# A change to a kernel

A Trainium2 kernel in raw Bass. Each change is traced through the code before it is run; then its result is given, and at the end why.

## The kernel

This version passes the check below. Parts that the changes do not touch are left out, as marked.

~~~python
from contextlib import ExitStack
import concourse.bass as bass
from concourse import mybir
from concourse.alu_op_type import AluOpType as ALU
ACT = mybir.ActivationFunctionType
F32 = mybir.dt.float32
BF16 = mybir.dt.bfloat16
I32 = mybir.dt.int32
AX = mybir.AxisListType.X
DVE_ENGINE = mybir.EngineType.DVE
def ceil_div(a, b):
    return -(-a // b)
def build(nc, x, src, dst, edge_type, edge_weight, mean_w, mean_b, msg_w, msg_b, embed, w_ih, w_hh,
          b_ih, b_hh, att_w, att, out):
    P = 128
    NODES, D = x.shape
    (EDGES,) = src.shape
    BLOCKS = ceil_div(NODES, P)
    LAST = NODES - (BLOCKS - 1) * P
    NPAD = BLOCKS * P
    CHUNKS = ceil_div(EDGES, P)
    EPAD = CHUNKS * P
    TAIL = EPAD - EDGES
    RING = 16
    HALF = RING // 2
    ITERS = ceil_div(CHUNKS + BLOCKS - 1, RING)
    STEPS = ITERS * RING
    CT = ceil_div(CHUNKS, P)
    CREST = CHUNKS - (CT - 1) * P
    KT = ceil_div(STEPS, P)
    KW = KT * P
    TYPES = embed.shape[0]
    ROW = D + TYPES
    NOBODY = 1 << 20
    EPS = 1e-5
    HEADS = att.shape[1]
    C = att.shape[2] // 2
# ... lines 38 to 44 stand in the diff
    ROUNDS3 = ceil_div(GATHER_COLS, RING)
# ... lines 46 to 52 stand in the diff
    MROW = D + 1
    Q = 4
    GROUPS = STEPS // Q
    PIECE = LNG // 2
    PIECES = ceil_div(BLOCKS, PIECE)
    OUTSIDE = 200.0
    QW = 256
    NQ = ceil_div(NPAD, QW)
    NATT = ceil_div(BLOCKS, 3)
# ... lines 62 to 68 stand in the diff
            return ctx.enter_context(nc.sbuf_tensor(name, shape, dt))
        def sem(name):
            return ctx.enter_context(nc.semaphore(name))
        def dram(name, shape, dt=F32):
            return nc.dram_tensor(name, shape, dt).ap()
        dst_pad = dram("dst_pad", (EPAD,), I32)
        src_pad = dram("src_pad", (EPAD,), I32)
        type_pad = dram("type_pad", (EPAD,), I32)
        weight_pad = dram("weight_pad", (EPAD,), F32)
        tables = [dram(f"table{n}", (NPAD, D)) for n in range(2)]
# ... lines 79 to 84 left out
        X = sb("X", [P, BLOCKS, D])
# ... lines 86 to 88 left out
        msg = big[:, NPAD:2 * NPAD]
        H = sb("H", [P, BLOCKS, D])
# ... lines 91 to 93 left out
        type_step = sb("type_step", [P, KW])
# ... lines 95 to 97 left out
        iota_k = sb("iota_k", [P, KW])
        pidx = sb("pidx", [P, 1])
        minus_p = sb("minus_p", [P, 1])
        kcol = sb("kcol", [P, KT])
# ... lines 102 to 107 left out
        first_dst = sb("first_dst", [P, CT], I32)
        prev_dst = sb("prev_dst", [P, CT], I32)
        fb_i = sb("fb_i", [P, CT], I32)
        pb_i = sb("pb_i", [P, CT], I32)
        fb = sb("fb", [P, CT])
        pb = sb("pb", [P, CT])
        adv = sb("adv", [P, CT])
        adv_sum = sb("adv_sum", [P, CT])
        one13 = sb("one13", [P, BLOCKS])
        start_step = sb("start_step", [P, CT])
        pad_start = sb("pad_start", [P, 1])
        vw = sb("vw", [P, CT, 2], BF16)
        chunk_idx = sb("chunk_idx", [P, KT], I32)
        blk = sb("blk", [P, KT])
        neg_base = sb("neg_base", [P, KT])
        brow = sb("brow", [1, KW])
        off_row = sb("off_row", [1, KW], I32)
        stats = sb("stats", [P, BLOCKS, 6])
        mv = sb("mv", [P, BLOCKS, 2])
        ve = sb("ve", [P, BLOCKS])
        sd = sb("sd", [P, BLOCKS])
# ... lines 129 to 132 left out
        vw_before = types_at[:, :, :].rearrange("p b t -> p (b t)")[:, 0:CT].bitcast(BF16).rearrange("p (t a) -> p t a", a=2)
# ... lines 134 to 142 left out
        before = sb("before", [P, BLOCKS])
# ... lines 144 to 148 left out
        w_mean = sb("w_mean", [P, 2, D])
        b_mean = sb("b_mean", [P, D])
        w_raw = msg[:, 0:8 * D].rearrange("p (g f) -> p g f", g=8)
        wT = sb("wT", [P, 8, D])
        emb = sb("emb", [TYPES, D])
        emb_b = sb("emb_b", [TYPES, D])
# ... lines 155 to 162 left out
        row_ends = type_step[:, 8 * P + 2 * BLOCKS * HEADS:8 * P + (2 * BLOCKS + 4) * HEADS]
        rowT = type_step[0:HEADS, 0:8 * P].rearrange("h (a p) -> h a p", a=8)
        carry = type_step[:, 8 * P + (2 * BLOCKS + 4) * HEADS:8 * P + (2 * BLOCKS + 6) * HEADS]
        sumsN = type_step[:, 8 * P:8 * P + BLOCKS * HEADS].rearrange("p (b h) -> p b h", h=HEADS)
        ratio = type_step[:, 8 * P + BLOCKS * HEADS:8 * P + 2 * BLOCKS * HEADS].rearrange("p (b h) -> p b h", h=HEADS)
        PS = ctx.enter_context(nc.psum_tensor("PS", [P, 8, 512], F32))
# ... lines 169 to 248 left out
        gathered3 = [sem(f"gathered3_{q}") for q in range(RING // G3)]
        ring_cleared = sem("ring_cleared")
        src3_loaded = sem("src3_loaded")
        low_made = sem("low_made")
        low_turned = sem("low_turned")
        low_ready = sem("low_ready")
        low_stored = sem("low_stored")
        lows_loaded = [sem(f"lows_loaded{n}") for n in range(2)]
# ... lines 257 to 263 stand in the diff
        picked_logits = sem("picked_logits")
        all_logits = sem("all_logits")
        ends_turn = sem("ends_turn")
        turned3 = sem("turned3")
        carry_row = sem("carry_row")
        exp_in = sem("exp_in")
        exp_out = sem("exp_out")
        sums_ready = sem("sums_ready")
        sums_written = sem("sums_written")
        sums_back = [sem(f"sums_back{n}") for n in range(FINAL)]
# ... lines 274 to 278 left out
        HWv = acc[:, 0:BLOCKS * ROW3].rearrange("p (b r) -> p b r", r=ROW3)
        al = hT[:, 0:CHUNKS * HEADS]
        al3 = al.rearrange("p (j h) -> p j h", h=HEADS)
        aj = H[:, :, :].rearrange("p b f -> p (b f)")[:, 0:CHUNKS * HEADS]
        aj3 = aj.rearrange("p (j h) -> p j h", h=HEADS)
        mx = msg[:, 0:CHUNKS * HEADS]
        mx3 = mx.rearrange("p (j h) -> p j h", h=HEADS)
        flat_ring = ring[:, :, :].rearrange("p a b -> p (a b)")
        flat_hot = onehot[:, :, :].rearrange("p a b -> p (a b)")
        dst3 = flat_ring[:, 0:CHUNKS].bitcast(I32)
        prev3 = flat_hot[:, 0:CHUNKS].bitcast(I32)
        not_start = w_step[:, 0:CHUNKS]
        start_low = dst_rel[:, 0:CHUNKS]
        src3 = src_idx[:, 0:CHUNKS]
        AN = CHUNKS * HEADS
# ... lines 294 to 307 stand in the diff
        picked = flat_ring[:, 0:2 * Q * MROW].rearrange("p (s r) -> p s r", r=MROW)
        sums_out = flat_ring[:, 2 * Q * MROW:(2 * Q + COPIES) * MROW].rearrange("p (s r) -> p s r", r=MROW)
        in_block = type_step
        acc_m = acc[:, 0:BLOCKS * MROW].rearrange("p (b r) -> p b r", r=MROW)
        pieces = [msg[:, n * COPIES * PIECE * MROW:(n + 1) * COPIES * PIECE * MROW] for n in range(2)]
        meanT = onehot[:, :, :].rearrange("p a b -> p (a b)")[:, 0:2 * LNG * P].rearrange("p (n k) -> p n k", n=2)
        rows3_bf = hT[:, 0:3 * KW // 2].bitcast(BF16).rearrange("p (a k) -> p a k", a=3)
        src_high = hT[:, 3 * KW // 2:5 * KW // 2].bitcast(I32)
        src_low = hT[:, 5 * KW // 2:7 * KW // 2].bitcast(I32)
        marks = big[:, 0:CT * P].bitcast(BF16).rearrange("p (t k) -> p t k", k=2 * P)
        ones_bf = big[:, CT * P:CT * P + P // 2].bitcast(BF16)
# ... lines 319 to 326 left out
        def _(sp):
            sp.wait_ge(consts_set, 1)
            for n, (full, pad, tail) in enumerate(((dst_pad, dst, pad_i), (src_pad, src, pad_z), (type_pad, edge_type, pad_z),
# ... lines 330 to 333 left out
                if n == 0:
                    sp.wait_ge(ring_cleared, 1)
                    sp.dma_start(raw3[0:P - 1, 0:CHUNKS], src[0:(P - 1) * CHUNKS].rearrange("(p j) -> p j", p=P - 1)
                                 ).then_inc(src3_loaded, 16)
                    sp.dma_start(raw3[P - 1:P, 0:CHUNKS - TAIL], src[(P - 1) * CHUNKS:EDGES].rearrange("(p j) -> p j", p=1)
# ... lines 339 to 343 left out
            sp.dma_start(b_mean[:, :], mean_b.rearrange("(a o) -> a o", a=1).broadcast_to([P, D])
                         ).then_inc(w_loaded, 16)
            sp.dma_start(w3[:, 0:D], att_w).then_inc(w_loaded, 16)
            sp.dma_start(emb[:, :], embed).then_inc(w_loaded, 16)
            sp.dma_start(emb_b[:, :], msg_b.rearrange("(a o) -> a o", a=1).broadcast_to([TYPES, D])).then_inc(w_loaded, 16)
            with nc.allow_non_contiguous_dma("a few columns of biases"):
# ... lines 350 to 371 left out
            for n in range(COPIES):
                half = (NPAD + P) // 2 * MROW
                for v in range(2):
                    sp.wait_ge(summed, (2 * n + v + 1) * (STEPS // (2 * COPIES + 3)))
                    sp.dma_start(back[n].rearrange("k r -> (k r)")[v * half:(v + 1) * half].rearrange("(p m) -> p m", p=P),
                                 msg[:, 0:half // P]).then_inc(backs_zeroed, 16)
# ... lines 378 to 385 left out
            def load_rows3(i, q):
                sp.dma_start(rows3[:, q * Q:(q + 1) * Q, :],
                             edge_rows[bass.ds(i * RING + q * Q, Q), :, :].rearrange("k a e -> a k e")
# ... lines 389 to 391 left out
            with sp.Fori(0, ITERS - 1) as i:
# ... lines 393 to 419 left out
            sp.dma_start(src3[:, 0:CHUNKS], src_pad.rearrange("(p j) -> p j", p=P)).then_inc(last_loaded, 16)
            sp.wait_ge(att_stored, NATT)
            sp.dma_start(logit_table.rearrange("(b p) h -> p b h", p=P), HWv[:, :, D:ROW3]).then_inc(logits_written, 16)
            def load_lows(i, m):
                sp.dma_start(lows[:, m % 2, :, :], low_rows[bass.ds(i * COLS3 + m * 2 * G3, 2 * G3), :].unsqueeze(0)
                             ).then_inc(lows_loaded[m % 2], 16)
            def low_round(i, first):
                for m in range(first, COLS3 // (2 * G3)):
                    sp.wait_ge(low_spread, i * GROUPS3 + 2 * (m - 1))
# ... lines 429 to 432 left out
            with sp.Fori(1, IT3) as i:
# ... lines 434 to 438 left out
            for n in range(FINAL):
# ... lines 440 to 443 left out
            sp.wait_ge(out_written, 16 * (FINAL + 1))
        @block.gpsimd
        def _(pool):
# ... lines 447 to 451 left out
            pool.iota(iota_k[:, :], pattern=[[1, KW]], base=0, channel_multiplier=0,
                      allow_small_or_imprecise_dtypes=True)
            pool.iota(pidx[:, :], pattern=[[0, 1]], base=0, channel_multiplier=1, allow_small_or_imprecise_dtypes=True)
            pool.iota(kcol[:, :], pattern=[[P, KT]], base=0, channel_multiplier=1,
# ... lines 456 to 459 left out
            with nc.allow_non_contiguous_dma("one number of each chunk"):
                for full, at, off in ((first_dst, 0, 0), (prev_dst, 1, P - 1)):
                    body, tail = P * P, (CT - 1) * P * P
# ... lines 463 to 465 left out
                    pool.dma_start(full[:, 1:CT - 1], dst[body + lead:tail + lead].rearrange("(t p e) -> p t e", p=P, e=P)[:, :, 0]
                                   ).then_inc(ends_loaded, 16)
                    pool.dma_start(full[0:CREST - 1, CT - 1:CT],
# ... lines 469 to 471 left out
                    pool.dma_start(full[CREST - 1:CREST, CT - 1:CT], dst[z:z + 1].rearrange("(p e) -> p e", p=1)
# ... lines 473 to 475 left out
            def gather_rows(n, pad):
                view = pad.rearrange("(c e) -> c e", e=P)
                dest = rows[n] if n == 3 else rows_i[n]
                for t in range(KT):
                    pool.indirect_dma_start(dest[:, t * P:(t + 1) * P], None, view,
                                            bass.IndirectOffsetOnAxis(ap=chunk_idx[:, t:t + 1], axis=0)
# ... lines 482 to 484 left out
            def edge_gathers(turn):
                pool.wait_ge(table_written, 16 * NLN * (turn + 1))
                with pool.Fori(0, ITERS) as i:
                    for h in range(2):
                        pool.wait_ge(staged, i * 2 + (2 * ITERS * turn + h + 1))
                        pool.sem_inc(pool_passed, 1)
                        for u in range(h * HALF, (h + 1) * HALF):
                            pool.indirect_dma_start(ring[:, u, 0:D], None, tables[turn],
                                                    bass.IndirectOffsetOnAxis(ap=idx_stage[:, u:u + 1], axis=0)
# ... lines 494 to 498 left out
            def scatter(q):
                for s in range(Q):
                    u = q * Q + s
                    pool.indirect_dma_start(back[u % COPIES], bass.IndirectOffsetOnAxis(ap=idx_stage[:, u:u + 1], axis=0),
                                            sums_out[:, u % COPIES, :], None, compute_op=ALU.add
                                            ).then_inc(scattered[u % COPIES], 16)
            with pool.Fori(0, ITERS) as i:
# ... lines 506 to 513 left out
            for b in range(BLOCKS):
                pool.indirect_dma_start(start_logits, bass.IndirectOffsetOnAxis(ap=begin_i[:, b:b + 1], axis=0),
                                        HWv[:, b, D + HEADS:ROW3], None, bounds_check=EPAD - 1, oob_is_err=False
# ... lines 517 to 519 left out
            pool.indirect_dma_start(first_logits[:, :], None, logit_table,
                                    bass.IndirectOffsetOnAxis(ap=first3[:, 0:1], axis=0)).then_inc(first_back, 16)
            def gather_round(i, columns):
                for q in range(ceil_div(columns, G3)):
                    pool.wait_ge(staged3, i * (RING // G3) + (q + 1))
                    pool.sem_inc(pool_passed, 1)
                    for u in range(q * G3, min(columns, (q + 1) * G3)):
                        pool.indirect_dma_start(stage3[:, u, :], None, logit_table,
                                                bass.IndirectOffsetOnAxis(ap=idx_stage[:, u:u + 1], axis=0)
                                                ).then_inc(gathered3[q], 16)
            with pool.Fori(0, ROUNDS3 - 1) as i:
                gather_round(i, RING)
            gather_round(ROUNDS3 - 1, TAIL3)
            pool.wait_ge(sums_written, 16)
            for b in range(BLOCKS):
                pool.indirect_dma_start(sumsN[:, b, :], None, sums_dram,
                                        bass.IndirectOffsetOnAxis(ap=end_i[:, b:b + 1], axis=0),
                                        bounds_check=EPAD - 1, oob_is_err=False).then_inc(sums_back[b // FB], 16)
        @block.scalar
        def _(act):
# ... lines 540 to 543 left out
            def normalize(n, g):
# ... lines 545 to 547 left out
                for b in range(g * LNG, min(BLOCKS, (g + 1) * LNG)):
                    ins = act.activation(H[:, b, :], X[:, b, :], ACT.Relu, bias=nmr[:, b:b + 1], scale=rstd[:, b:b + 1])
# ... lines 550 to 556 left out
            def store_h(n):
                for q in range(ceil_div(BLOCKS, 4)):
                    w = min(4, BLOCKS - 4 * q) * P
                    act.wait_ge(h_turned, ceil_div(BLOCKS, 4) * (n - 1) + q + 1)
                    act.activation(hT[:, q * 512:q * 512 + w], PS[:, q % 8, 0:w], ACT.Copy).then_inc(h_stored, 1)
            def edge_stages(turn):
                def stage(i, h):
                    act.activation(idx_stage[:, h * HALF:(h + 1) * HALF], src_idx[:, bass.ds(i * RING + h * HALF, HALF)],
# ... lines 565 to 567 left out
                with act.Fori(0, ITERS - 1) as i:
# ... lines 569 to 583 left out
            turned_out(2, type_step, 3)
# ... lines 585 to 594 left out
            def weigh(i, q):
                act.wait_ge(rows_picked, i * GI + (q + 1))
                for s in range(Q):
                    act.activation(picked[:, (q % 2) * Q + s, 0:D], PS[:, 2 + q % 2, s * P:(s + 1) * P], ACT.Copy,
                                   scale=w_step[:, bass.ds(i * RING + (q * Q + s), 1)])
                act.activation(picked[:, (q % 2) * Q:(q % 2 + 1) * Q, D], in_block[:, bass.ds(i * RING + q * Q, Q)], ACT.Copy
                               ).then_inc(rows_weighted, 1)
            def take(i, q):
                act.wait_ge(equals_summed, i * GI + (q + 1))
                act.wait_ge(places_ready, i * GI + (q + 1))
                for s in range(0, Q, 2):
                    u = q * Q + s
                    for v in (u, u + 1):
                        if not (isinstance(i, int) and i == 0 and v < COPIES):
# ... lines 609 to 619 left out
            with act.Fori(1, ITERS) as i:
# ... lines 621 to 623 left out
            for g in range(NLN):
                b0, b1 = g * LNG, min(BLOCKS, (g + 1) * LNG)
                act.wait_ge(counts_ready, g + 1)
                for b in range(b0, b1):
                    ins = act.activation(acc_m[:, b, 0:D], acc_m[:, b, 0:D], ACT.Copy, scale=rcount[:, b:b + 1])
# ... lines 629 to 641 left out
            for q in range(ceil_div(BLOCKS, 4)):
# ... lines 643 to 645 left out
            for q in range(ceil_div(NPAD, 512)):
                w = min(512, NPAD - 512 * q)
                act.wait_ge(msg_summed, q + 1)
                act.activation(msg[:, q * 512:q * 512 + w], PS[:, q % 2, 0:w], ACT.Copy).then_inc(msg_stored, 1)
            for q in range(NQ):
# ... lines 651 to 655 left out
                act.activation(gate[:, q % 2, 0, 0:w], PS[:, pr, 0:w], ACT.Sigmoid, bias=brz[:, 0:1]).then_inc(rz_ready, 1)
                act.activation(gate[:, q % 2, 1, 0:w], PS[:, pr, QW:QW + w], ACT.Sigmoid, bias=brz[:, 1:2]).then_inc(rz_ready, 1)
                act.wait_ge(n_summed, q + 1)
                act.activation(gate[:, q % 2, 2, 0:w], gate[:, q % 2, 3, 0:w], ACT.Tanh, bias=bcol[:, 2:3]).then_inc(n_ready, 1)
            layer_norm(3)
            store_h(3)
            for q in range(ceil_div(BLOCKS, 3)):
                k = min(3, BLOCKS - 3 * q)
                act.wait_ge(att_summed, q + 1)
                ins = act.activation(HWv[:, 3 * q:3 * q + k, :].rearrange("p b r -> p (b r)"), PS[:, q % 8, 0:k * ROW3], ACT.Copy)
                ins.then_inc(att_stored, 1)
            act.wait_ge(last_loaded, 80)
            def quarter(i, q):
                if isinstance(i, int) and i >= ROUNDS3 - 1:
                    return min(G3, max(0, TAIL3 - q * G3)) if i == ROUNDS3 - 1 else 0
                return G3
            def stage3_in(i, q):
                k = quarter(i, q)
                if k:
                    act.activation(idx_stage[:, q * G3:q * G3 + k], src3[:, bass.ds(i * RING + (ONEHOT_COLS + q * G3), k)],
                                   ACT.Copy).then_inc(staged3, 1)
            def stage3_out(i, q):
                k = quarter(i, q)
                if k:
                    act.wait_ge(gathered3[q], i * (16 * G3) + 16 * k)
                    act.activation(al3[:, bass.ds(i * RING + (ONEHOT_COLS + q * G3), k), :],
                                   stage3[:, q * G3:q * G3 + k, 0:HEADS], ACT.Copy).then_inc(all_logits, 1)
# ... lines 683 to 700 stand in the diff
                stage3_in(0, q)
# ... lines 702 to 709 stand in the diff
            act.activation(al[:, 0:AN], al[:, 0:AN], ACT.Exp).then_inc(exp_out, 1)
            act.wait_ge(exp_in, 3)
            act.activation(rowT[:, 5, :], rowT[:, 5, :], ACT.Exp).then_inc(exp_out, 1)
        @block.tensor
        def _(pe):
            pe.wait_ge(adv_ready, 1)
            pe.matmul(PS[:, 0, 0:CT], tri[:, :], adv[:, :], start=True, stop=False)
            pe.matmul(PS[:, 0, 0:CT], ones[:, :], adv_sum[:, :], start=False, stop=True).then_inc(adv_summed, 1)
            pe.wait_ge(low_made, 1)
            for t in range(KT):
# ... lines 720 to 722 left out
            for k in range(KT):
# ... lines 724 to 728 left out
            for k in range(KT):
# ... lines 730 to 736 left out
            def turn_rows(n):
                if n < 3:
                    pe.wait_ge(rows_ready[n], 1)
                else:
                    pe.wait_ge(rows_gathered[3], 16 * KT)
                if n >= 2:
                    pe.wait_ge(rows_stored, n - 1)
                for t in range(KT):
# ... lines 745 to 750 left out
            def turn_h(n):
                for q in range(ceil_div(BLOCKS, 4)):
                    if q >= 8:
                        pe.wait_ge(h_stored, ceil_div(BLOCKS, 4) * (n - 1) + q - 7)
# ... lines 755 to 759 left out
                pe.wait_ge(h_stored, ceil_div(BLOCKS, 4) * n)
            def edge_sums(turn):
                with pe.Fori(0, ITERS) as i:
                    for h in range(2):
                        pe.wait_ge(hot_ready, i * 2 + (2 * ITERS * turn + h + 1))
                        for u in range(h * HALF, (h + 1) * HALF):
# ... lines 766 to 769 left out
                            else:
                                pe.matmul(slot(u, D), ring[:, u, 0:D], onehot[:, u, :], start=True, stop=True
# ... lines 772 to 785 left out
            def spread_group(i, q):
                pe.wait_ge(rows3_loaded[q], i * 16 + 16)
                if not (isinstance(i, int) and i == 0 and q == 0):
# ... lines 789 to 792 left out
            def pick_rows(i, q, at):
                pe.wait_ge(picks_ready, i * GI + (q + 1))
                for s in range(Q):
                    ins = pe.matmul(PS[:, 2 + q % 2, s * P:(s + 1) * P], dstT[:, (q % 2) * Q + s, :],
                                    h_flat[:, bass.ds(at[q * Q + s], D)], start=True, stop=True)
                ins.then_inc(rows_picked, 1)
            def sum_equals(i, q):
                pe.wait_ge(rows_weighted, i * GI + (q + 1))
                pe.wait_ge(same_ready, i * GI + (q + 1))
                if not (isinstance(i, int) and i == 0 and q < 2):
# ... lines 803 to 807 left out
            def back_round(i, first, last):
                _, at = nc.values_load_multi_w_load_instructions(
                    off_row[0:1, bass.ds(i * RING, RING)], engines=[mybir.EngineType.PE], min_val=0,
                    max_val=(BLOCKS - 1) * D,
                    skip_runtime_bounds_check_because="the blocks are clamped where the offsets are made")
                for q in range(GI):
                    if q or not first:
                        sum_equals(i if q else i - 1, (q - 1) % GI)
                    if q < GI - 1 or not last:
# ... lines 817 to 820 left out
            with pe.Fori(1, ITERS - 1) as i:
# ... lines 822 to 832 left out
            def turn_means(g):
# ... lines 834 to 836 left out
                for j, b in enumerate(range(g * LNG, min(BLOCKS, (g + 1) * LNG))):
                    ins = pe.transpose(PS[:, 2 * (g % 2) + j // 4, (j % 4) * P:(j % 4 + 1) * P], acc_m[:, b, 0:D], ident[:, :])
# ... lines 839 to 854 left out
            for q in range(ceil_div(BLOCKS, 4)):
# ... lines 856 to 861 left out
            pe.wait_ge(types_stored, ceil_div(BLOCKS, 4))
            for q in range(ceil_div(NPAD, 512)):
# ... lines 864 to 869 left out
            pe.wait_ge(msg_stored, ceil_div(NPAD, 512))
# ... lines 871 to 878 left out
            for q in range(NQ):
# ... lines 880 to 884 left out
                m, hh = msg[:, q * QW:q * QW + w], hT[:, q * QW:q * QW + w]
# ... lines 886 to 895 left out
            for q in range(ceil_div(BLOCKS, 3)):
                k = min(3, BLOCKS - 3 * q)
                if q >= 8:
                    pe.wait_ge(att_stored, q - 7)
                for j in range(k):
                    b = 3 * q + j
                    ins = pe.matmul(PS[:, q % 8, j * ROW3:(j + 1) * ROW3], hT[:, b * P:(b + 1) * P], w3[:, :],
                                    start=True, stop=True)
                ins.then_inc(att_summed, 1)
# ... lines 905 to 932 stand in the diff
            pick_round(IT3 - 1, True)
            pe.wait_ge(ends_turn, 1)
            pe.transpose(PS[0:HEADS, 0, 0:P], row_ends[:, 0:HEADS], ident[:, :])
            pe.transpose(PS[0:HEADS, 0, P:2 * P], row_ends[:, HEADS:2 * HEADS], ident[:, :]).then_inc(turned3, 1)
            pe.wait_ge(carry_row, 1)
            pe.transpose(PS[:, 1, 0:HEADS], rowT[:, 2, :], ident[0:HEADS, 0:HEADS]).then_inc(turned3, 1)
# ... lines 939 to 943 left out
        def _(dve):
            steps_of_dve = [0]
            def link(ins):
                steps_of_dve[0] += 1
                ins.then_inc(dve_done, 1)
                dve.wait_ge(dve_done, steps_of_dve[0])
# ... lines 950 to 952 left out
            dve.tensor_scalar(minus_p[:, :], pidx[:, :], -1.0, None, ALU.mult)
            dve.memset(one13[:, :], 1.0)
            dve.memset(vw[:, :, :], 1.0)
            dve.tensor_scalar(ident[:, :], iota_k[:, 0:P], pidx[:, 0:1], None, ALU.is_equal)
            dve.tensor_scalar(tri[:, :], iota_k[:, 0:P], pidx[:, 0:1], None, ALU.is_ge)
            link(dve.tensor_scalar(pad_start[:, :], pidx[:, :], float(CREST), 1.0e6, ALU.is_ge, ALU.mult))
            dve.wait_ge(ends_loaded, 128)
            dve.tensor_scalar(dump[:, :], pidx[:, :], float(NPAD), None, ALU.add)
            dve.tensor_scalar(pick[:, 0, :], ones[0:3, :], pidx[0:3, 0:1], 2.0, ALU.mult, ALU.is_equal)
            dve.tensor_scalar(pick[:, 1, :], ones[0:3, :], pidx[0:3, 0:1], 2.0, ALU.mult, ALU.is_lt)
            shift = P.bit_length() - 1
            dve.tensor_scalar(fb_i[:, :], first_dst[:, :], shift, None, ALU.arith_shift_right)
            link(dve.tensor_scalar(pb_i[:, :], prev_dst[:, :], shift, None, ALU.arith_shift_right))
            dve.tensor_copy(fb[:, :], fb_i[:, :])
            link(dve.tensor_copy(pb[:, :], pb_i[:, :]))
            link(dve.scalar_tensor_tensor(out=adv[:, :], in0=fb[:, :], scalar=-1.0, in1=pb[:, :], op0=ALU.add, op1=ALU.subtract))
            dve.tensor_copy(vw[:, :, 1], adv[:, :])
            link(dve.tensor_tensor_scan(adv_sum[:, :], one13[:, 0:CT], adv[:, :], 0.0, ALU.mult, ALU.add))
            dve.tensor_tensor(adv_sum[:, :], adv_sum[:, :], adv[:, :], ALU.subtract).then_inc(adv_ready, 1)
            dve.wait_ge(adv_ready, 1)
            dve.tensor_copy(vw_before[:, :, 1], adv_sum[:, :])
# ... lines 974 to 980 stand in the diff
            link(dve.tensor_tensor(start_step[:, CT - 1:CT], start_step[:, CT - 1:CT], pad_start[:, :], ALU.add))
            dve.memset(ones_bf, 1.0)
            for t in range(CT):
                w = min(2 * P, KW - t * P)
                ins = dve.tensor_scalar(marks[:, t, 0:w], iota_k[:, t * P:t * P + w], start_step[:, t:t + 1], None, ALU.is_ge)
            ins.then_inc(steps_marked, 1)
            dve.wait_ge(steps_summed, 1)
            pairs = PS[:, 1, 0:2 * KT].rearrange("p (k a) -> p k a", a=2)
            dve.tensor_scalar(chunk_idx[:, :], pairs[:, :, 0], -1.0, None, ALU.add).then_inc(chunks_known, 1)
            link(dve.tensor_tensor(blk[:, :], pairs[:, :, 1], kcol[:, :], ALU.add))
            dve.tensor_scalar(neg_base[:, :], blk[:, :], -float(P), None, ALU.mult)
            link(dve.tensor_tensor(brow[:, :], PS[0:1, 2:6, :].rearrange("p a b -> p (a b)")[:, 0:KW], iota_k[0:1, :], ALU.add))
            link(dve.tensor_scalar(brow[:, :], brow[:, :], float(BLOCKS - 1), 0.0, ALU.min, ALU.max))
            dve.tensor_scalar(off_row[:, :], brow[:, :], float(ROW), None, ALU.mult).then_inc(chunks_known, 1)
            dve.wait_ge(chunks_known, 2)
            dve.memset(msg, 0.0).then_inc(zeros_ready, 1)
# ... lines 997 to 1007 left out
            def scales(n, g):
# ... lines 1009 to 1011 left out
                dve.scalar_tensor_tensor(out=nmr[:, b0:b1], in0=mv[:, b0:b1, 0], scalar=-1.0,
                                         in1=rstd[:, b0:b1], op0=ALU.mult, op1=ALU.mult).then_inc(ln_scale, 1)
# ... lines 1014 to 1023 left out
            dve.wait_ge(rows_gathered[0], 16 * KT)
            for t in range(KT):
# ... lines 1026 to 1028 left out
            dve.wait_ge(rows_gathered[2], 16 * KT)
            dve.wait_ge(rows_gathered[1], 16 * KT)
            dve.tensor_scalar(src_high, rows_i[1], -P, None, ALU.bitwise_and)
            link(dve.tensor_scalar(src_low, rows_i[1], P - 1, None, ALU.bitwise_and))
# ... lines 1033 to 1035 left out
            dve.tensor_scalar(rows[2], rows_i[2], 0.0, float(TYPES - 1), ALU.max, ALU.min).then_inc(rows_ready[2], 1)
            dve.wait_ge(rows_turned, 3)
            link(dve.memset(acc[:, :], 0.0))
            def edge_adds(turn):
                width = (ROW, D)[turn]
                def hots(i, h):
                    k = bass.ds(i * RING + h * HALF, HALF)
                    us = slice(h * HALF, (h + 1) * HALF)
                    lane = iota_k[:, 0:P].unsqueeze(1).broadcast_to([P, HALF, P])
                    rel = dst_rel[:, k].unsqueeze(2).broadcast_to([P, HALF, P])
                    ins = dve.tensor_tensor(onehot[:, us, :], lane, rel, ALU.is_equal)
                    if turn == 0:
                        kinds = iota_k[:, 0:TYPES].unsqueeze(1).broadcast_to([P, HALF, TYPES])
                        kind = type_step[:, k].unsqueeze(2).broadcast_to([P, HALF, TYPES])
                        ins = dve.tensor_tensor(ring[:, us, D:ROW], kinds, kind, ALU.is_equal)
                    ins.then_inc(hot_ready, 1)
                def adds(i, h, at):
                    for s in range(HALF):
# ... lines 1054 to 1057 left out
                        a = acc[:, bass.ds(at[u], width)]
                        dve.tensor_tensor(a, a, slot(u, width), ALU.add).then_inc(added, 1)
                def body(i, more):
                    _, at = nc.values_load_multi_w_load_instructions(
                        off_row[0:1, bass.ds(i * RING, RING)], engines=[DVE_ENGINE], min_val=0,
# ... lines 1063 to 1066 left out
                    if more:
# ... lines 1068 to 1070 left out
                with dve.Fori(0, ITERS - 1) as i:
# ... lines 1072 to 1078 left out
            dve.tensor_scalar(off_row[:, :], brow[:, :], float(D), None, ALU.mult).then_inc(places_scaled, 1)
            acc_r = acc[:, :].rearrange("p (b r) -> p b r", r=ROW)
            layer_norm(1, lambda bs: dve.tensor_tensor(X[:, bs, :], X[:, bs, :], acc_r[:, bs, 0:D], ALU.add))
            link(dve.tensor_scalar(in_block[:, :], dst_rel[:, :], float(P), None, ALU.is_lt))
            link(dve.scalar_tensor_tensor(out=in_block[:, :], in0=dst_rel[:, :], scalar=0.0, in1=in_block[:, :],
                                          op0=ALU.is_ge, op1=ALU.mult))
            GI = RING // Q
            def mark(i, q):
                gs = slice((q % 2) * Q, (q % 2 + 1) * Q)
                k = bass.ds(i * RING + q * Q, Q)
# ... lines 1089 to 1091 left out
                dve.tensor_scalar(dstT[:, gs, :], quad(0), pidx[:, 0:1], None, ALU.is_equal).then_inc(picks_ready, 1)
                dve.tensor_tensor(same[:, gs, :], quad(1), src_idx[:, k].unsqueeze(2).broadcast_to([P, Q, P]), ALU.is_equal
                                  ).then_inc(same_raw, 1)
                dve.tensor_scalar(src_less[:, q * Q:(q + 1) * Q], src_idx[:, k], dump[:, 0:1], None, ALU.subtract
                                  ).then_inc(less_ready, 1)
                dve.wait_ge(same_raw, done)
                dve.tensor_tensor(same[:, gs, :], same[:, gs, :], tri[:, :].unsqueeze(1).broadcast_to([P, Q, P]), ALU.mult
# ... lines 1099 to 1103 left out
                dve.scalar_tensor_tensor(out=last_src[:, q * Q:(q + 1) * Q], in0=equals[:, q * Q:(q + 1) * Q], scalar=1.0,
                                         in1=src_less[:, q * Q:(q + 1) * Q], op0=ALU.is_equal, op1=ALU.mult
                                         ).then_inc(void_marked, 1)
                dve.wait_ge(void_marked, done)
                for s in range(Q):
                    u = q * Q + s
                    if not (isinstance(i, int) and i == 0):
# ... lines 1111 to 1115 left out
            with dve.Fori(1, ITERS) as i:
                for q in range(GI):
                    mark(i, q)
            dve.tensor_copy(types_at[:, :, :], acc_r[:, :, D:ROW])
            dve.tensor_reduce(degree[:, :], acc_r[:, :, D:ROW], AX, ALU.add).then_inc(degree_ready, 1)
            dve.tensor_tensor(X[:, :, :], X[:, :, :], b_mean[:, :].unsqueeze(1).broadcast_to([P, BLOCKS, D]), ALU.add
# ... lines 1122 to 1125 left out
            link(dve.tensor_tensor_scan(before[:, :], one13[:, :], total[:, :], 0.0, ALU.mult, ALU.add))
            link(dve.tensor_tensor(before[:, :], before[:, :], total[:, :], ALU.subtract))
            dve.tensor_scalar(empty[:, :], degree[:, :], 0.0, float(NOBODY), ALU.is_equal, ALU.mult)
            link(dve.tensor_tensor(upto[:, :], before[:, :], PS[:, 0, 0:BLOCKS], ALU.add))
            link(dve.tensor_tensor(upto[:, :], upto[:, :], empty[:, :], ALU.add))
            dve.tensor_tensor(begin_i[:, :], upto[:, :], degree[:, :], ALU.subtract)
# ... lines 1132 to 1136 left out
            dve.tensor_copy(w3[:, D:ROW3], PS[:, 4, 0:HA]).then_inc(w3_ready, 1)
# ... lines 1138 to 1146 left out
            for g in range(NLN):
# ... lines 1148 to 1157 left out
                link(dve.tensor_scalar(rcount[:, b0:b1], acc_m[:, b0:b1, D], 1.0, None, ALU.max))
# ... lines 1159 to 1163 left out
            scales(2, NLN - 1)
            link(dve.memset(acc[:, 0:NPAD], 0.0))
            dve.wait_ge(h_stored, 2 * ceil_div(BLOCKS, 4))
            edge_adds(1)
            dve.memset(sumsN[:, :, :], 0.0)
            dve.wait_ge(last_loaded, 80)
            link(dve.tensor_tensor(not_start, dst3, prev3, ALU.is_equal))
# ... lines 1171 to 1177 stand in the diff
                dve.wait_ge(gru_turned, q + 1)
                dve.tensor_tensor(X[:, 2 * q:2 * q + k, :].rearrange("p b f -> p (b f)"),
                                  X[:, 2 * q:2 * q + k, :].rearrange("p b f -> p (b f)"), PS[:, q % 2, 0:k * P], ALU.add
                                  ).then_inc(gru_added, 1)
            for q in range(NQ):
                w = min(QW, NPAD - QW * q)
                pr = 2 + 2 * (q % 2)
                r, z, n, t = (gate[:, q % 2, a, 0:w] for a in range(4))
# ... lines 1186 to 1188 left out
                link(dve.scalar_tensor_tensor(out=t, in0=PS[:, pr + 1, QW:QW + w], scalar=bcol[:, 5:6], in1=r,
                                              op0=ALU.add, op1=ALU.mult))
                dve.tensor_tensor(t, t, PS[:, pr + 1, 0:w], ALU.add).then_inc(n_summed, 1)
                if q >= 1:
                    gru_add(q - 1)
                dve.wait_ge(n_ready, q + 1)
                link(dve.tensor_tensor(t, hT[:, q * QW:q * QW + w], n, ALU.subtract))
                link(dve.tensor_tensor(t, t, z, ALU.mult))
                dve.tensor_tensor(t, t, n, ALU.add).then_inc(gru_ready, 1)
            gru_add(NQ - 1)
# ... lines 1199 to 1240 stand in the diff
            dve.wait_ge(first_back, 16)
            dve.wait_ge(filled_back, 16)
            for h in range(HEADS):
                ins = dve.tensor_tensor_scan(aj3[:, :, h], not_start, aj3[:, :, h], first_logits[:, HEADS + h:HEADS + h + 1],
                                             ALU.mult, ALU.add)
            link(ins)
            dve.wait_ge(all_logits, (ROUNDS3 - 1) * (RING // G3) + ceil_div(TAIL3, G3))
            a = al[:, 0:AN]
            link(dve.tensor_tensor(a, a, aj, ALU.add))
            link(dve.scalar_tensor_tensor(out=a, in0=a, scalar=0.2, in1=a, op0=ALU.mult, op1=ALU.max))
            for h in range(HEADS):
                ins = dve.tensor_tensor_scan(mx3[:, :, h], start_low, al3[:, 0:CHUNKS, h], -BIG, ALU.add, ALU.max)
# ... lines 1253 to 1256 left out
            dve.tensor_copy(carry[:, 0:1], pidx[:, :]).then_inc(ends_turn, 1)
# ... lines 1258 to 1264 left out
            for h in range(HEADS):
                ins = dve.tensor_tensor_scan(mx3[:, :, h], start_low, al3[:, 0:CHUNKS, h], carry[:, h:h + 1], ALU.add, ALU.max)
            link(ins)
            link(dve.tensor_tensor(aj[:, HEADS:AN], mx[:, 0:AN - HEADS], mx[:, HEADS:AN], ALU.subtract))
            link(dve.tensor_tensor(aj[:, 0:HEADS], carry[:, 0:HEADS], mx[:, 0:HEADS], ALU.subtract))
            dve.tensor_tensor(aj3, aj3, start_low.unsqueeze(2).broadcast_to([P, CHUNKS, HEADS]), ALU.add).then_inc(exp_in, 1)
            dve.tensor_tensor(a, a, mx, ALU.subtract).then_inc(exp_in, 1)
            link(dve.tensor_tensor(rowT[:, 5, :], rowT[:, 2, :], rowT[:, 3, :], ALU.subtract))
            dve.tensor_tensor(rowT[:, 5, :], rowT[:, 5, :], rowT[:, 1, :], ALU.add).then_inc(exp_in, 1)
            dve.wait_ge(exp_out, 3)
            for h in range(HEADS):
                ins = dve.tensor_tensor_scan(mx3[:, :, h], aj3[:, :, h], al3[:, 0:CHUNKS, h], 0.0, ALU.mult, ALU.add)
# ... lines 1277 to 1281 left out
            link(dve.tensor_tensor_scan(rowT[:, 6, :], rowT[:, 5, :], rowT[:, 4, :], 0.0, ALU.mult, ALU.add))
# ... lines 1283 to 1285 left out
            for h in range(HEADS):
                ins = dve.tensor_tensor_scan(mx3[:, :, h], aj3[:, :, h], al3[:, 0:CHUNKS, h], carry[:, HEADS + h:HEADS + h + 1],
                                             ALU.mult, ALU.add)
            ins.then_inc(sums_ready, 1)
            for n in range(FINAL):
# ... lines 1291 to 1294 left out
                link(dve.tensor_tensor(ratio[:, bs, :], ratio[:, bs, :], sumsN[:, bs, :], ALU.mult))
                values = HWv[:, bs, 0:D].rearrange("p b (h c) -> p b h c", h=HEADS)
                link(dve.tensor_tensor(values, values, ratio[:, bs, :].unsqueeze(3).broadcast_to([P, FB, HEADS, C]), ALU.mult))
                dve.tensor_tensor(X[:, bs, :], X[:, bs, :], HWv[:, bs, 0:D], ALU.add).then_inc(out_ready, 1)
# ... lines 1299 to 1315 left out
~~~

## The check

Each version is built for the chip and then run in the instruction-level simulator with its race detector on. The run must end, and the outputs must be finite and agree with the reference within bounds. A version can fail by a data race, a semaphore race, a deadlock, NaN or inf, wrong values, a read of memory that it has not written, or a refusal by the build. The simulator fills memory that was never written with NaN and refuses most reads of bytes that still belong to an earlier tile.

## Change 1, to the kernel above

~~~diff
--- before.py
+++ after.py
@@ -38,7 +38,7 @@
     HA = 2 * HEADS
     ROW3 = D + HA
     BIG = 1.0e38
-    IT3 = 32
+    IT3 = 35
     COLS3 = 2 * RING
     ONEHOT_COLS = IT3 * COLS3
     GATHER_COLS = CHUNKS - ONEHOT_COLS
@@ -46,7 +46,9 @@
     TAIL3 = GATHER_COLS - (ROUNDS3 - 1) * RING
     G3 = 4
     GROUPS3 = COLS3 // G3
-    HB = HEADS * BLOCKS
+    LOWS = 2 * P
+    HIGHS = ceil_div(BLOCKS, 2)
+    HM = HEADS * HIGHS
     LNG = 6
     NLN = ceil_div(BLOCKS, LNG)
     COPIES = 8
@@ -62,7 +64,7 @@
     FINAL = 7
     FB = BLOCKS // FINAL
     WL = 16 * (11 + 2 * HEADS)
-    assert D == P and BLOCKS % FINAL == 0 and KT == CT and ROUNDS3 - 2 <= IT3 and TAIL3 > 0
+    assert D == P and BLOCKS % FINAL == 0 and KT == CT and ROUNDS3 < IT3 and TAIL3 > 0
     ctx = ExitStack()
     with ctx:
         def sb(name, shape, dt=F32):
@@ -257,7 +259,7 @@
         parts3_ready = sem("parts3_ready")
         low_spread = sem("low_spread")
         low_apart = sem("low_apart")
-        low_hot = sem("low_hot")
+        low_hot = [sem(f"low_hot{v}") for v in range(2)]
         high_hot = sem("high_hot")
         picked3 = sem("picked3")
         multiplied3 = sem("multiplied3")
@@ -294,14 +296,19 @@
         raw3 = flat_ring[:, 0:KW].bitcast(I32)
         low_i = flat_hot[:, 0:KW].bitcast(I32)
         lowT = flat_hot[:, 0:KW // 2].bitcast(BF16)
-        products = msg[:, 0:4 * G3 * HB].rearrange("p (n s m) -> p n s m", n=2, m=HB)
-        highs = msg[:, 4 * G3 * HB:4 * G3 * (HB + BLOCKS)].rearrange("p (n s b) -> p n s b", n=2, b=BLOCKS)
-        at3 = 4 * G3 * (HB + BLOCKS)
-        apart = msg[:, at3:at3 + G3 * P].bitcast(BF16).rearrange("p (n k) -> p n k", n=2)
-        low_hots = msg[:, at3 + G3 * P:at3 + 2 * G3 * P].bitcast(BF16).rearrange("p (n k) -> p n k", n=2)
-        lows = msg[0:1, at3 + 2 * G3 * P:at3 + 4 * G3 * P].bitcast(BF16).rearrange("p (n s e) -> p n s e", n=2, e=P)
-        parts3 = msg[:, at3 + 4 * G3 * P:at3 + 4 * G3 * P + 3 * HB // 2].bitcast(BF16).rearrange("p (a m) -> p a m", a=3)
-        left3 = products[:, 0, 0, :]
+        B3 = 2 * G3
+        taken = [0]
+        def part_of_msg(columns):
+            taken[0] += columns
+            return msg[:, taken[0] - columns:taken[0]]
+        products = part_of_msg(2 * B3 * HM).rearrange("p (n s m) -> p n s m", n=2, m=HM)
+        highs = part_of_msg(2 * B3 * HIGHS).rearrange("p (n s b) -> p n s b", n=2, b=HIGHS)
+        apart = part_of_msg(2 * G3 * P).bitcast(BF16).rearrange("p (n k) -> p n k", n=4)
+        low_hots = [part_of_msg(2 * G3 * P).bitcast(BF16).rearrange("p (n k) -> p n k", n=4) for v in range(2)]
+        lows = type_step[0:1, 0:B3 * P].bitcast(BF16).rearrange("p (n s e) -> p n s e", n=2, e=P)
+        parts3 = part_of_msg(3 * HM).bitcast(BF16).rearrange("p (a v m) -> p a v m", a=3, v=2)
+        left3 = products[:, 0, 0:2, :]
+        spread_bank = (0, 1, 6, 7)
         ones_row = flat_ring[0:1, KW:KW + P // 2].bitcast(BF16)
         dstT = onehot[:, 0:2 * Q, :]
         same = onehot[:, 2 * Q:4 * Q, :]
@@ -683,18 +690,23 @@
             def low_hots3(i, g):
                 n = i * GROUPS3 + g
                 act.wait_ge(low_spread, n + 1)
-                act.activation(apart[:, g % 2, :], PS[:, g % 2, :], ACT.Abs, bias=minus_p[:, 0:1]).then_inc(low_apart, 1)
+                if not (isinstance(i, int) and i == 0 and g < 4):
+                    act.wait_ge(low_hot[1], n - 3)
+                act.activation(apart[:, g % 4, :], PS[:, spread_bank[g % 4], :], ACT.Abs, bias=minus_p[:, 0:1]
+                               ).then_inc(low_apart, 1)
                 act.wait_ge(low_apart, n + 1)
-                if not (isinstance(i, int) and i == 0 and g < 2):
-                    act.wait_ge(picked3, n - 1)
-                act.activation(low_hots[:, g % 2, :], apart[:, g % 2, :], ACT.Relu, bias=1.0, scale=-1.0).then_inc(low_hot, 1)
-            def logit_round(i):
+                if not (isinstance(i, int) and i == 0 and g < 4):
+                    act.wait_ge(picked3, n - 3)
+                act.activation(low_hots[0][:, g % 4, :], apart[:, g % 4, :], ACT.Relu, bias=1.0, scale=-1.0
+                               ).then_inc(low_hot[0], 1)
+            def logit_round(i, gathers=True):
                 for q in range(RING // G3):
                     if not isinstance(i, int) or i < IT3:
                         low_hots3(i, 2 * q)
                         low_hots3(i, 2 * q + 1)
-                    stage3_out(i, q)
-                    if not isinstance(i, int) or quarter(i + 1, q):
+                    if gathers:
+                        stage3_out(i, q)
+                    if gathers and quarter(i + 1 if isinstance(i, int) else i, q):
                         act.wait_ge(all_logits, i * (RING // G3) + (q + 1))
                         stage3_in(i + 1, q)
             for q in range(RING // G3):
@@ -702,8 +714,10 @@
             logit_round(0)
             with act.Fori(1, ROUNDS3 - 2) as i:
                 logit_round(i)
-            for i in range(ROUNDS3 - 2, max(IT3, ROUNDS3)):
+            for i in range(ROUNDS3 - 2, ROUNDS3):
                 logit_round(i)
+            with act.Fori(ROUNDS3, IT3) as i:
+                logit_round(i, gathers=False)
             act.wait_ge(exp_in, 1)
             act.activation(aj, aj, ACT.Exp).then_inc(exp_out, 1)
             act.wait_ge(exp_in, 2)
@@ -905,28 +919,31 @@
             pe.wait_ge(att_stored, NATT)
             def spread_low(i, g):
                 pe.wait_ge(lows_loaded[(g // 2) % 2], i * (16 * GROUPS3 // 4) + 16 * (g // 4 + 1))
-                if not (isinstance(i, int) and i == 0 and g < 2):
-                    pe.wait_ge(low_apart, i * GROUPS3 + (g - 1))
-                pe.matmul(PS[:, g % 2, :], ones_row, lows[:, (g // 2) % 2, (g % 2) * G3:(g % 2 + 1) * G3, :].rearrange("p s e -> p (s e)"),
+                if not (isinstance(i, int) and i == 0 and g < 4):
+                    pe.wait_ge(low_apart, i * GROUPS3 + (g - 3))
+                pe.matmul(PS[:, spread_bank[g % 4], :], ones_row,
+                          lows[:, (g // 2) % 2, (g % 2) * G3:(g % 2 + 1) * G3, :].rearrange("p s e -> p (s e)"),
                           start=True, stop=True).then_inc(low_spread, 1)
             def pick_logits(i, g):
-                pe.wait_ge(low_hot, i * GROUPS3 + (g + 1))
-                if not (isinstance(i, int) and i == 0 and g < 2):
-                    pe.wait_ge(multiplied3, i * GROUPS3 + (g - 1))
+                for v in range(2):
+                    pe.wait_ge(low_hot[v], i * GROUPS3 + (g + 1))
+                if not (isinstance(i, int) and i == 0 and g < 4):
+                    pe.wait_ge(multiplied3, i * (GROUPS3 // 2) + (g // 2 - 1))
                 for s in range(G3):
-                    for a in range(3):
-                        ins = pe.matmul(PS[:, 2 + 2 * (g % 2) + s // 2, (s % 2) * 256:(s % 2) * 256 + HB],
-                                        low_hots[:, g % 2, s * P:(s + 1) * P], parts3[:, a, :], start=(a == 0), stop=(a == 2))
+                    for v in range(2):
+                        for a in range(3):
+                            ins = pe.matmul(PS[:, 2 + g % 4, s * P:s * P + HM], low_hots[v][:, g % 4, s * P:(s + 1) * P],
+                                            parts3[:, a, v, :], start=(v == 0 and a == 0), stop=(v == 1 and a == 2))
                 ins.then_inc(picked3, 1)
+            AHEAD3 = 3
             def pick_round(i, last):
                 for g in range(GROUPS3):
-                    if g < GROUPS3 - 1:
-                        spread_low(i, g + 1)
-                    elif not last:
-                        spread_low(i + 1, 0)
+                    if g + AHEAD3 < GROUPS3 or not last:
+                        spread_low(i, g + AHEAD3)
                     pick_logits(i, g)
             pe.wait_ge(parts3_ready, 1)
-            spread_low(0, 0)
+            for g in range(AHEAD3):
+                spread_low(0, g)
             pick_round(0, False)
             with pe.Fori(1, IT3 - 1) as i:
                 pick_round(i, False)
@@ -974,7 +991,7 @@
             for t in range(CT):
                 dve.memset(vw_before[:, t, 0:1], float(t))
             dve.wait_ge(src3_loaded, 32)
-            link(dve.tensor_scalar(low_i, raw3, P - 1, None, ALU.bitwise_and))
+            link(dve.tensor_scalar(low_i, raw3, LOWS - 1, None, ALU.bitwise_and))
             dve.tensor_copy(flat_ring[:, 0:KW], low_i).then_inc(low_made, 1)
             dve.wait_ge(adv_summed, 1)
             link(dve.tensor_tensor(start_step[:, :], fb[:, :], PS[:, 0, 0:CT], ALU.subtract))
@@ -1171,7 +1188,7 @@
             link(dve.memset(not_start[0:1, 0:1], 0.0))
             link(dve.tensor_scalar(start_low, not_start, -1.0, BIG, ALU.add, ALU.mult))
             dve.tensor_reduce(row_ends[:, HEADS:HEADS + 1], start_low, AX, ALU.min)
-            link(dve.tensor_scalar(src3[:, 0:ONEHOT_COLS], src3[:, 0:ONEHOT_COLS], shift, None, ALU.arith_shift_right))
+            link(dve.tensor_scalar(src3[:, 0:ONEHOT_COLS], src3[:, 0:ONEHOT_COLS], shift + 1, None, ALU.arith_shift_right))
             dve.memset(ones_row, 1.0)
             def gru_add(q):
                 k = min(QW, NPAD - QW * q) // P
@@ -1199,42 +1216,54 @@
             dve.wait_ge(gru_added, NQ)
             layer_norm(3)
             dve.wait_ge(att_stored, NATT)
-            own = HWv[:, :, D:D + HEADS].rearrange("p b h -> p h b")
-            part = lambda a: parts3[:, a, :].rearrange("p (h b) -> p h b", h=HEADS)
-            left = left3.rearrange("p (h b) -> p h b", h=HEADS)
-            link(dve.tensor_copy(part(0), own))
-            link(dve.tensor_tensor(left, own, part(0), ALU.subtract))
-            link(dve.tensor_copy(part(1), left))
-            link(dve.tensor_tensor(left, left, part(1), ALU.subtract))
-            dve.tensor_copy(part(2), left).then_inc(parts3_ready, 1)
+            link(dve.memset(left3, 0.0))
+            for v in range(2):
+                count = (BLOCKS - v + 1) // 2
+                ins = dve.tensor_copy(left3[:, v, :].rearrange("p (h b) -> p h b", h=HEADS)[:, :, 0:count],
+                                      HWv[:, v:BLOCKS:2, D:D + HEADS].rearrange("p b h -> p h b"))
+            link(ins)
+            link(dve.tensor_copy(parts3[:, 0, :, :], left3))
+            link(dve.tensor_tensor(left3, left3, parts3[:, 0, :, :], ALU.subtract))
+            link(dve.tensor_copy(parts3[:, 1, :, :], left3))
+            link(dve.tensor_tensor(left3, left3, parts3[:, 1, :, :], ALU.subtract))
+            dve.tensor_copy(parts3[:, 2, :, :], left3).then_inc(parts3_ready, 1)
             dve.wait_ge(parts3_ready, 1)
+            def low_hots_second(i, g):
+                dve.wait_ge(low_apart, i * GROUPS3 + (g + 1))
+                if not (isinstance(i, int) and i == 0 and g < 4):
+                    dve.wait_ge(picked3, i * GROUPS3 + (g - 3))
+                dve.tensor_scalar(low_hots[1][:, g % 4, :], apart[:, g % 4, :], float(P), None, ALU.is_equal
+                                  ).then_inc(low_hot[1], 1)
             def high_hots3(i, m):
-                dve.tensor_tensor(highs[:, m % 2, :, :], iota_k[:, 0:BLOCKS].unsqueeze(1).broadcast_to([P, 2 * G3, BLOCKS]),
-                                  src3[:, bass.ds(i * COLS3 + m * 2 * G3, 2 * G3)].unsqueeze(2).broadcast_to([P, 2 * G3, BLOCKS]),
+                dve.tensor_tensor(highs[:, m % 2, :, :], iota_k[:, 0:HIGHS].unsqueeze(1).broadcast_to([P, B3, HIGHS]),
+                                  src3[:, bass.ds(i * COLS3 + m * B3, B3)].unsqueeze(2).broadcast_to([P, B3, HIGHS]),
                                   ALU.is_equal).then_inc(high_hot, 1)
             def take_logits(i, last):
                 M3 = GROUPS3 // 2
                 for m in range(M3):
+                    more = m < M3 - 1 or not last
+                    if more:
+                        low_hots_second(i, 2 * m + 2)
+                        low_hots_second(i, 2 * m + 3)
                     dve.wait_ge(high_hot, i * M3 + (m + 1))
-                    for v in range(2):
-                        g = 2 * m + v
-                        dve.wait_ge(picked3, i * GROUPS3 + (g + 1))
-                        dve.tensor_tensor(
-                            products[:, m % 2, v * G3:(v + 1) * G3, :].rearrange("p s (h b) -> p s h b", h=HEADS),
-                            PS[:, 2 + 2 * (g % 2):4 + 2 * (g % 2), :].rearrange("p c (s m) -> p (c s) m", s=2)[:, :, 0:HB].rearrange(
-                                "p s (h b) -> p s h b", h=HEADS),
-                            highs[:, m % 2, v * G3:(v + 1) * G3, :].unsqueeze(2).broadcast_to([P, G3, HEADS, BLOCKS]),
-                            ALU.mult).then_inc(multiplied3, 1)
-                    if m < M3 - 1:
+                    dve.wait_ge(picked3, i * GROUPS3 + (2 * m + 2))
+                    dve.tensor_tensor(
+                        products[:, m % 2, :, :].rearrange("p s (h b) -> p s h b", h=HEADS),
+                        PS[:, 2 + 2 * (m % 2):4 + 2 * (m % 2), :].rearrange("p c (s m) -> p (c s) m", m=P)[:, :, 0:HM].rearrange(
+                            "p s (h b) -> p s h b", h=HEADS),
+                        highs[:, m % 2, :, :].unsqueeze(2).broadcast_to([P, B3, HEADS, HIGHS]),
+                        ALU.mult).then_inc(multiplied3, 1)
+                    if more:
                         high_hots3(i, m + 1)
-                    elif not last:
-                        high_hots3(i + 1, 0)
-                    dve.wait_ge(multiplied3, i * GROUPS3 + (2 * m + 2))
-                    dve.tensor_reduce(al3[:, bass.ds(i * COLS3 + m * 2 * G3, 2 * G3), :],
+                    dve.wait_ge(multiplied3, i * M3 + (m + 1))
+                    dve.tensor_reduce(al3[:, bass.ds(i * COLS3 + m * B3, B3), :],
                                       products[:, m % 2, :, :].rearrange("p s (h b) -> p s h b", h=HEADS), AX, ALU.add
                                       ).then_inc(picked_logits, 1)
+            low_hots_second(0, 0)
+            low_hots_second(0, 1)
             high_hots3(0, 0)
-            with dve.Fori(0, IT3 - 1) as i:
+            take_logits(0, False)
+            with dve.Fori(1, IT3 - 1) as i:
                 take_logits(i, False)
             take_logits(IT3 - 1, True)
             dve.wait_ge(picked_logits, IT3 * GROUPS3 // 2)
~~~

### Trace

1. Hunks in order.
 - `IT3` 32→35, so ONEHOT_COLS 1024→1120, and GATHER_COLS and ROUNDS3 shrink.
 - `HB` gives way to `LOWS` = 256, `HIGHS` and `HM`; the assert becomes `ROUNDS3 < IT3`.
 - `low_hot` becomes two semaphores.
 - The views in `msg` are relaid: four slots for `apart` and `low_hots`, two for `products` and `highs`. `lows` moves to `type_step` partition 0; `spread_bank` is (0,1,6,7).
 - Act: `low_hots3` with four slots; round loops split, `gathers=False` at the end.
 - PE: spreads run three ahead; picks use banks 2..5, six matmuls per column block.
 - DVE: mask 255, shift 8, split of even and odd blocks, `low_hots_second`, one product per pair of groups.

2. Arithmetic of the selection. `low_i` is src & 255 and the high part is src >> 8 (`shift` is 7, plus 1). With b = src//128, the high part is b//2 and low is 128·(b%2)+p. `apart` is |low−p|. Relu(1−apart) is 1 only at low = p. `is_equal` to 128 holds only at low = p+128, because low is never negative. Integers to 255 are exact in bf16. The table slice `v:BLOCKS:2` has `(BLOCKS - v + 1) // 2` entries, which for an odd count such as 63 gives 32 and 31; the hole is filled by `memset(left3, 0.0)`. The values agree.

3. Does everything fit? The old slots of 256 columns bound HB to 256; for HEADS = 4 that means BLOCKS ≤ 64 and HM ≤ 128, the new slot. With HEADS = 4 and BLOCKS = 63 (an example; the sizes are not printed), `msg` use is 2048+512+1024+2·1024+384 = 6016 of 8064 columns, below the old 7466. The bitcasts give 4·512 elements for `apart`, 3·2·HM for `parts3`, and 2·8·128 for `lows` from 1024 columns. PSUM: s·128+HM ends by column 512, inside the bank.

4. Accumulation. Each block s runs v=0,a=0 with start, then five without, before the next s starts. The Trainium skill's PSUM page says `first_mm` clears the bits over the whole bank and quadrants, not data. The prior block is already complete, so clearing its bits costs nothing.

5. Does `lows` in `type_step` collide with other tenants? `row_ends`, `sumsN`, `ratio` and `carry` begin at or after column 8·P = 1024; `lows` ends at 1024. `in_block` is read by Act's `weigh`, well before attention; SP passes `sp.wait_ge(att_stored, NATT)` before the place where `load_lows` is even defined. `rowT` shares partition 0, but its printed uses follow DVE's `wait_ge(picked_logits, IT3 * GROUPS3 // 2)`, by which time every spread has read `lows`. Some early `rowT` lines are left out and are not judged. Loader: SP's wait `i * GROUPS3 + 2 * (m - 1)` covers both spreads of load m−2, which is still the right count.

6. Spread slots. Group n takes `spread_bank[n % 4]`, last read by Abs of n−4, and waits `low_apart` ≥ n−3. First trip: spreads 0,1,2 go out, then 3 inside g=0 with no wait, then 4 waiting for low_apart ≥ 1. At the round's end, g=5,6,7 call `spread_low(i, 8..10)`; for g=8 the loaded value is 32i+48 = 32(i+1)+16, and the bank and parity match because 8 is a multiple of four. Last round: only g ≤ 4 spreads ahead, so groups 5,6,7 are the end. Banks 6 and 7 were attention outputs, and PE has waited for `att_stored` NATT.

7. `apart` and hots. Abs n overwrites slot n%4: DVE's read of n−4 is covered by `low_hot[1]` ≥ n−3. Act's own Relu n−4: spread n follows pick n−4 in PE's stream, which waited both `low_hot` ≥ n−3, and Abs waits for that spread. Relu n and `low_hots_second` n each wait `picked3` ≥ n−3, so pick n−4 has finished reading. Both readers of `apart` wait low_apart ≥ n+1. Ordered.

8. Pick banks. Pick n overwrites 2+n%4, read by the product of pair n//2−2; it waits `multiplied3` ≥ 4i+g//2−1, exactly that pair. For g=4 in round 0 it is 1. Product m reads banks 2..3 or 4..5 after `picked3` ≥ 8i+2m+2; PE can meanwhile write only the other pair. No bank conflict.

9. Can the four engines wait in a ring? At trip m DVE wants Abs 2m+3. Spread 2m+3 is issued before pick 2m, after pick 2m−1; it needs low_apart ≥ 2m. Abs 2m+3 needs low_hot[1] ≥ 2m, made at earlier trips, and Relu 2m+2 ahead of it needs picked3 ≥ 2m−1. All are earlier events. DVE then waits for pick 2m+1; its hots exist and it needs multiplied3 ≥ m−1. Spread 2m+4, ahead of that pick, needs load m+2, which needs only low_spread ≥ 2m+2. No ring. Round 0 starts with seconds 0 and 1, and m=0 makes 2 and 3; m=3 makes 8 and 9; the last m of the last round makes none, so the count is 8·35.

10. Other DVE slots. `highs[(m+1)%2]` was read by product m−1, finished by the previous trip's multiplied3 wait. `products[m%2]` was read by reduce m−2, issued before product m−1 and so also finished by the previous trip's multiplied3 wait. The reduce waits multiplied3 ≥ 4i+m+1. `left3` is consumed before `parts3_ready` is waited on.

11. Gather rounds. The example CHUNKS = 1563 gives GATHER_COLS = 443, ROUNDS3 = 28 and TAIL3 = 11. Act runs 0, 1..25, then 26 and 27, then 28..34 without gathers. In the dynamic loop `quarter(i, q)` returns G3 and `stage3_in(i+1)` reaches 26, a full round. Trip 26 stages 27 with 4,4,3,0; trip 27 stages none. The pool's tail waits and `gathered3` values (64·27+48 for q=2) match. The final `all_logits` is 27·4+3, as DVE waits.

12. Operand rules. bf16 hots sit in SBUF, Act reads fp32 PSUM, and the product has one PSUM input. `low_rows`' extent is not printed; rows to 1119 are needed and the transposes run over all KT blocks of the chunks.

13. Weighing. The riskiest new access is the overwrite of the shared `apart` slot, now read by two engines; `act.wait_ge(low_hot[1], n - 3)` closes it. The next is `lows` under `rowT`, closed by the `picked_logits` wait. No fault was found, so the forecast is a pass, with residual doubt over left-out lines.

Verdict before the run: it passes the check (chance of passing: 85 in 100).

### Result

The version passed the check.

## Why change 1 passed

A near version failed with a data race:

~~~text
PsumBankConflict: PSUM bank conflict (core 0): Activation READ(PS) and the earlier DVE READ(PS) both use PSUM bank 0, partitions 0-31, and nothing orders them: the earlier instruction is DVE instruction #7482 and engine Activation is only synchronized with DVE instructions through #7481.
[cut]
~~~

From that version to this one (the hunks that bear on the fault; 2 others are left out):

~~~diff
--- before.py
+++ after.py
@@ -305,7 +304,7 @@
         products = part_of_msg(2 * B3 * HM).rearrange("p (n s m) -> p n s m", n=2, m=HM)
         highs = part_of_msg(2 * B3 * HIGHS).rearrange("p (n s b) -> p n s b", n=2, b=HIGHS)
-        apart = part_of_msg(G3 * P).bitcast(BF16).rearrange("p (n k) -> p n k", n=2)
+        apart = part_of_msg(2 * G3 * P).bitcast(BF16).rearrange("p (n k) -> p n k", n=4)
         low_hots = [part_of_msg(2 * G3 * P).bitcast(BF16).rearrange("p (n k) -> p n k", n=4) for v in range(2)]
-        lows = part_of_msg(B3 * P)[0:1, :].bitcast(BF16).rearrange("p (n s e) -> p n s e", n=2, e=P)
+        lows = type_step[0:1, 0:B3 * P].bitcast(BF16).rearrange("p (n s e) -> p n s e", n=2, e=P)
         parts3 = part_of_msg(3 * HM).bitcast(BF16).rearrange("p (a v m) -> p a v m", a=3, v=2)
         left3 = products[:, 0, 0:2, :]
@@ -692,10 +691,12 @@
                 n = i * GROUPS3 + g
                 act.wait_ge(low_spread, n + 1)
-                act.activation(apart[:, g % 2, :], PS[:, spread_bank[g % 4], :], ACT.Abs, bias=minus_p[:, 0:1]
+                if not (isinstance(i, int) and i == 0 and g < 4):
+                    act.wait_ge(low_hot[1], n - 3)
+                act.activation(apart[:, g % 4, :], PS[:, spread_bank[g % 4], :], ACT.Abs, bias=minus_p[:, 0:1]
                                ).then_inc(low_apart, 1)
                 act.wait_ge(low_apart, n + 1)
                 if not (isinstance(i, int) and i == 0 and g < 4):
                     act.wait_ge(picked3, n - 3)
-                act.activation(low_hots[0][:, g % 4, :], apart[:, g % 2, :], ACT.Relu, bias=1.0, scale=-1.0
+                act.activation(low_hots[0][:, g % 4, :], apart[:, g % 4, :], ACT.Relu, bias=1.0, scale=-1.0
                                ).then_inc(low_hot[0], 1)
             def logit_round(i, gathers=True):
@@ -921,5 +922,4 @@
                 if not (isinstance(i, int) and i == 0 and g < 4):
                     pe.wait_ge(low_apart, i * GROUPS3 + (g - 3))
-                    pe.wait_ge(low_hot[1], i * GROUPS3 + (g - 3))
                 pe.matmul(PS[:, spread_bank[g % 4], :], ones_row,
                           lows[:, (g // 2) % 2, (g % 2) * G3:(g % 2 + 1) * G3, :].rearrange("p s e -> p (s e)"),
@@ -1231,8 +1230,8 @@
             dve.wait_ge(parts3_ready, 1)
             def low_hots_second(i, g):
-                dve.wait_ge(low_spread, i * GROUPS3 + (g + 1))
+                dve.wait_ge(low_apart, i * GROUPS3 + (g + 1))
                 if not (isinstance(i, int) and i == 0 and g < 4):
                     dve.wait_ge(picked3, i * GROUPS3 + (g - 3))
-                dve.tensor_scalar(low_hots[1][:, g % 4, :], PS[:, spread_bank[g % 4], :], second[:, 0:1], None, ALU.is_equal
+                dve.tensor_scalar(low_hots[1][:, g % 4, :], apart[:, g % 4, :], float(P), None, ALU.is_equal
                                   ).then_inc(low_hot[1], 1)
             def high_hots3(i, m):
~~~

The riskiest point is the spread result in banks 0, 1, 6 and 7, which feeds two one-hot halves made by two engines. In this stage of the passing version only Act's `ACT.Abs` reads those banks. DVE's `low_hots_second` reads the SBUF copy, `apart[:, g % 4, :]`, behind `dve.wait_ge(low_apart, i * GROUPS3 + (g + 1))`. DVE's logit product reads only banks 2 to 5.

In the near version DVE read `PS[:, spread_bank[g % 4], :]` itself after waiting for that group's `low_spread` and, past the first four groups, for the pick four groups earlier, but never for that group's Abs. Act's Abs waited for the same `low_spread`, so neither reader waited for the other. The message shows this shape: a DVE read, #7482, and an Activation read of bank 0, with Act synchronized only through #7481. The pair is likely `is_equal` and Abs of one group, since the message prints no source lines. That version's PE wait on `low_hot[1]` guarded only the next overwrite.

The deciding rule is that two engines may not use one PSUM bank in the same quadrant unordered, reads included. The message enforces it, and the Trainium skill's PSUM page records ScalarE and VectorE reads colliding on trn2.

Moving the second read to `apart` creates a slot-reuse hazard, closed by four slots and `act.wait_ge(low_hot[1], n - 3)` before the next Abs.

The trace in hindsight. The forecast was right. Steps 6 to 8 decided it. Step 6 takes Abs as the reader of the spread banks, step 7 orders DVE's reads of `apart`, and step 8 keeps the product in banks 2 to 5. The trace never states that two readers of one spread bank would conflict, and step 13 ranks the `apart` overwrite first, so the hazard shown by the near run is closed only by implication.

Recounted: 6016 and 7466 columns, 32i+48, 280 second hots, 64·27+48 and 27·4+3.

Steps 3 and 11 use example sizes that are not printed. Steps 5 and 12 rest partly on left-out lines; the pass settles those doubts for the simulator only, and a chip run is not run.

To carry over. When work on one PSUM result is split between ScalarE and VectorE, check that their reads of the bank are ordered with each other as well as with the TensorE write; if one reads an SBUF copy instead, check that copy's reuse wait too.
